# Ranking and scatter of the by-source edge order split into an early column range and a remaining range

A Trainium2 kernel in raw Bass, reviewed for correctness before it was run.

## The reference

~~~python
import numpy as np
import jax
import jax.numpy as jnp
def _softmax(x, axis=-1):
    return jax.nn.softmax(x, axis=axis)
def _gelu(x):
    return jax.nn.gelu(x, approximate=True)
def _silu(x):
    return jax.nn.silu(x)
def _sigmoid(x):
    return jax.nn.sigmoid(x)
def _layernorm(x, axis=-1, eps=1e-05):
    m = jnp.mean(x, axis=axis, keepdims=True)
    v = jnp.var(x, axis=axis, keepdims=True)
    return (x - m) / jnp.sqrt(v + eps)
def _scatter_add(tgt, idx, src, axis=0):
    return tgt.at[idx].add(src)
def _segment_sum(src, seg, n):
    return jax.ops.segment_sum(src, seg, n)
kernel_name = 'mk_gnn_resnorm_d4_gnn_r16_85355c'
def setup_inputs(seed: int=0):
    np.random.seed(seed)
    _w = jnp.asarray
    def _rec_inputs():
        import jax
        import jax.numpy as jnp
        _gk = jax.random.key(seed)
        x = -0.0005121 + 1.001 * jax.random.normal(jax.random.fold_in(_gk, 1), (3125, 64), jnp.float32)
        _s = jax.random.randint(jax.random.fold_in(_gk, 2), (50000,), 0, 3125, jnp.int32)
        _d = jax.random.randint(jax.random.fold_in(_gk, 3), (50000,), 0, 3125, jnp.int32)
        _loop = jnp.arange(3125, dtype=jnp.int32)
        src = jnp.concatenate([_s, _d, _loop])
        dst = jnp.concatenate([_d, _s, _loop])
        _o = jnp.argsort(dst, stable=True)
        src = src[_o]
        dst = dst[_o]
        edge_attr_16 = 0.000196303 + 1.00016 * jax.random.normal(jax.random.fold_in(_gk, 11), (103125, 16), jnp.float32)
        edge_attr_64 = 1.36993e-05 + 0.999972 * jax.random.normal(jax.random.fold_in(_gk, 12), (103125, 64), jnp.float32)
        edge_attr_9 = 0.000739051 + 0.999958 * jax.random.normal(jax.random.fold_in(_gk, 13), (103125, 9), jnp.float32)
        return (x, src, dst, edge_attr_16, edge_attr_64, edge_attr_9)
    x, src, dst, edge_attr_16, edge_attr_64, edge_attr_9 = _rec_inputs()
    def _L0_gnn_setup():
        import jax, jax.numpy as jnp
        import numpy as np
        N = 3125
        E = 50000
        IN_NF = 64
        HID = 128
        OUT_NF = 64
        L = 4
        EH = HID // 2
        C = 1.0
        def _w(k, shape):
            return jax.random.normal(k, shape, dtype=jnp.float32) / np.sqrt(shape[-2]).astype(np.float32)
        key = jax.random.key(seed)
        ks = jax.random.split(key, 10)
        h = jax.random.normal(ks[0], (N, IN_NF), dtype=jnp.float32)
        edges = jax.random.randint(ks[1], (2, E), 0, N, dtype=jnp.int32)
        return {'h': h, 'edges': edges, 'W_in': _w(ks[2], (IN_NF, HID)), 'b_in': jnp.zeros((HID,), jnp.float32), 'eW1': _w(ks[3], (L, 2 * HID, EH)), 'eb1': jnp.zeros((L, EH), jnp.float32), 'eW2': _w(ks[4], (L, EH, EH)), 'eb2': jnp.zeros((L, EH), jnp.float32), 'nW1': _w(ks[5], (L, HID + EH, HID)), 'nb1': jnp.zeros((L, HID), jnp.float32), 'nW2': _w(ks[6], (L, HID, HID)), 'nb2': jnp.zeros((L, HID), jnp.float32), 'W_out': _w(ks[7], (HID, OUT_NF)), 'b_out': jnp.zeros((OUT_NF,), jnp.float32)}
    _L0_gnn_all = _L0_gnn_setup()
    _L0_gnn_in = {k: v for k, v in _L0_gnn_all.items() if k in ('W_in', 'b_in', 'eW1', 'eb1', 'eW2', 'eb2', 'nW1', 'nb1', 'nW2', 'nb2', 'W_out', 'b_out')}
    del _L0_gnn_all
    def _L1_gnn_setup():
        import jax, jax.numpy as jnp
        import numpy as np
        N, E = (625, 20000)
        D, S, HE = (64, 9, 64)
        H, DQK, DV = (8, 16, 16)
        OK, OV = (H * DQK, H * DV)
        EPS_BN = 1e-05
        def tensor_product(x_e, sh, w, C):
            acc = sh[:, 0:1] * (x_e @ C[:, 0, :])
            for s in range(1, S):
                acc = acc + sh[:, s:s + 1] * (x_e @ C[:, s, :])
            return acc * w
        def mlp2(x, w1, b1, w2, b2):
            return jax.nn.relu(x @ w1 + b1) @ w2 + b2
        key = jax.random.key(seed)
        ks = jax.random.split(key, 20)
        g = lambda k, shape, fan: jax.random.normal(k, shape, jnp.float32) / np.float32(np.sqrt(fan))
        return {'tfn_features': jax.random.normal(ks[0], (N, D), jnp.float32), 'edge_features': jax.random.normal(ks[1], (E, HE), jnp.float32), 'edge_sh': jax.random.normal(ks[2], (E, S), jnp.float32), 'Wq': g(ks[3], (D, OK), D), 'Cqk': g(ks[4], (D, S, OK), D * S), 'Cv': g(ks[5], (D, S, OV), D * S), 'k_w1': g(ks[6], (HE, HE), HE), 'k_b1': jnp.zeros((HE,), jnp.float32), 'k_w2': g(ks[7], (HE, OK), HE), 'k_b2': jnp.zeros((OK,), jnp.float32), 'v_w1': g(ks[8], (HE, HE), HE), 'v_b1': jnp.zeros((HE,), jnp.float32), 'v_w2': g(ks[9], (HE, OV), HE), 'v_b2': jnp.zeros((OV,), jnp.float32), 'W_out': g(ks[10], (OV, D), OV), 'W_self': g(ks[11], (D, D), D), 'gamma': jnp.ones((D,), jnp.float32), 'beta': jnp.zeros((D,), jnp.float32), 'edge_index': jax.random.randint(ks[12], (2, E), 0, N, dtype=jnp.int32)}
    _L1_gnn_all = _L1_gnn_setup()
    _L1_gnn_in = {k: v for k, v in _L1_gnn_all.items() if k in ('Wq', 'Cqk', 'Cv', 'k_w1', 'k_b1', 'k_w2', 'k_b2', 'v_w1', 'v_b1', 'v_w2', 'v_b2', 'W_out', 'W_self', 'gamma', 'beta')}
    del _L1_gnn_all
    def _L2_gnn_setup():
        import jax, jax.numpy as jnp
        import numpy as np
        N_NODES = 6250
        N_EDGES = 100000
        HIDDEN = 64
        EDGE_DIM = 16
        key = jax.random.key(seed)
        ks = jax.random.split(key, 9)
        x = jax.random.normal(ks[0], (N_NODES, HIDDEN), dtype=jnp.float32)
        edge_index = jax.random.randint(ks[1], (2, N_EDGES), 0, N_NODES, dtype=jnp.int32)
        edge_attr = jax.random.normal(ks[2], (N_EDGES, EDGE_DIM), dtype=jnp.float32)
        s1 = 1.0 / np.sqrt(HIDDEN * 2 + EDGE_DIM)
        s2 = 1.0 / np.sqrt(HIDDEN)
        s3 = 1.0 / np.sqrt(HIDDEN * 2)
        W1 = jax.random.uniform(ks[3], (HIDDEN * 2 + EDGE_DIM, HIDDEN), jnp.float32, -s1, s1)
        b1 = jax.random.uniform(ks[4], (HIDDEN,), jnp.float32, -s1, s1)
        W2 = jax.random.uniform(ks[5], (HIDDEN, HIDDEN), jnp.float32, -s2, s2)
        b2 = jax.random.uniform(ks[6], (HIDDEN,), jnp.float32, -s2, s2)
        W3 = jax.random.uniform(ks[7], (HIDDEN * 2, HIDDEN), jnp.float32, -s3, s3)
        b3 = jax.random.uniform(ks[8], (HIDDEN,), jnp.float32, -s3, s3)
        return {'x': x, 'edge_index': edge_index, 'edge_attr': edge_attr, 'W1': W1, 'b1': b1, 'W2': W2, 'b2': b2, 'W3': W3, 'b3': b3}
    _L2_gnn_all = _L2_gnn_setup()
    _L2_gnn_in = {k: v for k, v in _L2_gnn_all.items() if k in ('W1', 'b1', 'W2', 'b2', 'W3', 'b3')}
    del _L2_gnn_all
    def _L3_gnn_setup():
        import jax, jax.numpy as jnp
        import numpy as np
        N_NODES = 6250
        N_EDGES = 100000
        D_FEAT = 64
        key = jax.random.key(seed)
        k1, k2 = jax.random.split(key)
        x = jax.random.normal(k1, (N_NODES, D_FEAT), dtype=jnp.float32)
        edge_index = jax.random.randint(k2, (2, N_EDGES), 0, N_NODES, dtype=jnp.int64)
        return {'x': x, 'edge_index': edge_index}
    _L3_gnn_all = _L3_gnn_setup()
    _L3_gnn_in = {k: v for k, v in _L3_gnn_all.items() if k in ()}
    del _L3_gnn_all
    return {'x': x, 'src': src, 'dst': dst, 'edge_attr_16': edge_attr_16, 'edge_attr_64': edge_attr_64, 'edge_attr_9': edge_attr_9, 'L0_gnn_W_in': _L0_gnn_in['W_in'], 'L0_gnn_b_in': _L0_gnn_in['b_in'], 'L0_gnn_eW1': _L0_gnn_in['eW1'], 'L0_gnn_eb1': _L0_gnn_in['eb1'], 'L0_gnn_eW2': _L0_gnn_in['eW2'], 'L0_gnn_eb2': _L0_gnn_in['eb2'], 'L0_gnn_nW1': _L0_gnn_in['nW1'], 'L0_gnn_nb1': _L0_gnn_in['nb1'], 'L0_gnn_nW2': _L0_gnn_in['nW2'], 'L0_gnn_nb2': _L0_gnn_in['nb2'], 'L0_gnn_W_out': _L0_gnn_in['W_out'], 'L0_gnn_b_out': _L0_gnn_in['b_out'], 'L1_gnn_Wq': _L1_gnn_in['Wq'], 'L1_gnn_Cqk': _L1_gnn_in['Cqk'], 'L1_gnn_Cv': _L1_gnn_in['Cv'], 'L1_gnn_k_w1': _L1_gnn_in['k_w1'], 'L1_gnn_k_b1': _L1_gnn_in['k_b1'], 'L1_gnn_k_w2': _L1_gnn_in['k_w2'], 'L1_gnn_k_b2': _L1_gnn_in['k_b2'], 'L1_gnn_v_w1': _L1_gnn_in['v_w1'], 'L1_gnn_v_b1': _L1_gnn_in['v_b1'], 'L1_gnn_v_w2': _L1_gnn_in['v_w2'], 'L1_gnn_v_b2': _L1_gnn_in['v_b2'], 'L1_gnn_W_out': _L1_gnn_in['W_out'], 'L1_gnn_W_self': _L1_gnn_in['W_self'], 'L1_gnn_gamma': _L1_gnn_in['gamma'], 'L1_gnn_beta': _L1_gnn_in['beta'], 'L2_gnn_W1': _L2_gnn_in['W1'], 'L2_gnn_b1': _L2_gnn_in['b1'], 'L2_gnn_W2': _L2_gnn_in['W2'], 'L2_gnn_b2': _L2_gnn_in['b2'], 'L2_gnn_W3': _L2_gnn_in['W3'], 'L2_gnn_b3': _L2_gnn_in['b3']}
def reference(x, src, dst, edge_attr_16, edge_attr_64, edge_attr_9, L0_gnn_W_in, L0_gnn_b_in, L0_gnn_eW1, L0_gnn_eb1, L0_gnn_eW2, L0_gnn_eb2, L0_gnn_nW1, L0_gnn_nb1, L0_gnn_nW2, L0_gnn_nb2, L0_gnn_W_out, L0_gnn_b_out, L1_gnn_Wq, L1_gnn_Cqk, L1_gnn_Cv, L1_gnn_k_w1, L1_gnn_k_b1, L1_gnn_k_w2, L1_gnn_k_b2, L1_gnn_v_w1, L1_gnn_v_b1, L1_gnn_v_w2, L1_gnn_v_b2, L1_gnn_W_out, L1_gnn_W_self, L1_gnn_gamma, L1_gnn_beta, L2_gnn_W1, L2_gnn_b1, L2_gnn_W2, L2_gnn_b2, L2_gnn_W3, L2_gnn_b3):
    import jax
    import jax.numpy as jnp
    def _L0_gnn_ref(h, edges, W_in, b_in, eW1, eb1, eW2, eb2, nW1, nb1, nW2, nb2, W_out, b_out):
        import jax, jax.numpy as jnp
        import numpy as np
        N = 3125
        E = 50000
        IN_NF = 64
        HID = 128
        OUT_NF = 64
        L = 4
        EH = HID // 2
        C = 1.0
        def _w(k, shape):
            return jax.random.normal(k, shape, dtype=jnp.float32) / np.sqrt(shape[-2]).astype(np.float32)
        row, col = (edges[0], edges[1])
        h = h @ W_in + b_in
        def layer(hc, p):
            w1, b1, w2, b2, m1, c1, m2, c2 = p
            m = jnp.concatenate([hc[row], hc[col]], axis=1)
            m = jax.nn.silu(m @ w1 + b1)
            m = jax.nn.silu(m @ w2 + b2)
            agg = jax.ops.segment_sum(m, row, num_segments=N) * C
            z = jnp.concatenate([hc, agg], axis=1)
            z = jax.nn.silu(z @ m1 + c1)
            z = z @ m2 + c2
            return (hc + z, None)
        h, _ = jax.lax.scan(layer, h, (eW1, eb1, eW2, eb2, nW1, nb1, nW2, nb2))
        return h @ W_out + b_out
    def _L1_gnn_ref(tfn_features, edge_features, edge_sh, Wq, Cqk, Cv, k_w1, k_b1, k_w2, k_b2, v_w1, v_b1, v_w2, v_b2, W_out, W_self, gamma, beta, edge_index):
        import jax, jax.numpy as jnp
        import numpy as np
        N, E = (625, 20000)
        D, S, HE = (64, 9, 64)
        H, DQK, DV = (8, 16, 16)
        OK, OV = (H * DQK, H * DV)
        EPS_BN = 1e-05
        def tensor_product(x_e, sh, w, C):
            acc = sh[:, 0:1] * (x_e @ C[:, 0, :])
            for s in range(1, S):
                acc = acc + sh[:, s:s + 1] * (x_e @ C[:, s, :])
            return acc * w
        def mlp2(x, w1, b1, w2, b2):
            return jax.nn.relu(x @ w1 + b1) @ w2 + b2
        edge_dst, edge_src = (edge_index[0], edge_index[1])
        n = tfn_features.shape[0]
        q = (tfn_features @ Wq).reshape(n, H, DQK)
        x_dst = tfn_features[edge_dst]
        wk = mlp2(edge_features, k_w1, k_b1, k_w2, k_b2)
        wv = mlp2(edge_features, v_w1, v_b1, v_w2, v_b2)
        k = tensor_product(x_dst, edge_sh, wk, Cqk).reshape(-1, H, DQK)
        v = tensor_product(x_dst, edge_sh, wv, Cv).reshape(-1, H, DV)
        attn = jnp.einsum('ehd,ehd->eh', q[edge_src], k)
        amax = jax.ops.segment_max(attn, edge_src, num_segments=n)
        ex = jnp.exp(attn - amax[edge_src])
        denom = jax.ops.segment_sum(ex, edge_src, num_segments=n)
        alpha = ex / (denom[edge_src] + 1e-16)
        upd = jax.ops.segment_sum(v * alpha[..., None], edge_src, num_segments=n)
        upd = upd.reshape(n, OV) @ W_out
        out = tfn_features @ W_self + upd
        mu = out.mean(axis=0)
        var = out.var(axis=0)
        return (out - mu) * jax.lax.rsqrt(var + EPS_BN) * gamma + beta
    def _L2_gnn_ref(x, edge_index, edge_attr, W1, b1, W2, b2, W3, b3):
        import jax, jax.numpy as jnp
        import numpy as np
        N_NODES = 6250
        N_EDGES = 100000
        HIDDEN = 64
        EDGE_DIM = 16
        src, dst = (edge_index[0], edge_index[1])
        m_in = jnp.concatenate([x[src], x[dst], edge_attr], axis=-1)
        h = jax.nn.silu(m_in @ W1 + b1)
        messages = jax.nn.silu(h @ W2 + b2)
        agg = jax.ops.segment_sum(messages, dst, num_segments=x.shape[0])
        node_in = jnp.concatenate([x, agg], axis=-1)
        return jax.nn.silu(node_in @ W3 + b3)
    def _L3_gnn_ref(x, edge_index):
        import jax, jax.numpy as jnp
        import numpy as np
        N_NODES = 6250
        N_EDGES = 100000
        D_FEAT = 64
        from_, to_ = (edge_index[0], edge_index[1])
        n = x.shape[0]
        deg = jax.ops.segment_sum(jnp.ones_like(to_, dtype=x.dtype), to_, num_segments=n)
        deg_inv = jnp.where(deg > 0, 1.0 / jnp.sqrt(deg), 0.0)
        norm = deg_inv[from_] * deg_inv[to_]
        m_j = norm[:, None] * x[from_]
        out = jax.ops.segment_sum(m_j, to_, num_segments=n)
        return out
    edge_index = jnp.stack([src, dst])
    x = _layernorm(x + _L0_gnn_ref(x, edge_index, L0_gnn_W_in, L0_gnn_b_in, L0_gnn_eW1, L0_gnn_eb1, L0_gnn_eW2, L0_gnn_eb2, L0_gnn_nW1, L0_gnn_nb1, L0_gnn_nW2, L0_gnn_nb2, L0_gnn_W_out, L0_gnn_b_out), axis=-1)
    x = _layernorm(x + _L1_gnn_ref(x, edge_attr_64, edge_attr_9, L1_gnn_Wq, L1_gnn_Cqk, L1_gnn_Cv, L1_gnn_k_w1, L1_gnn_k_b1, L1_gnn_k_w2, L1_gnn_k_b2, L1_gnn_v_w1, L1_gnn_v_b1, L1_gnn_v_w2, L1_gnn_v_b2, L1_gnn_W_out, L1_gnn_W_self, L1_gnn_gamma, L1_gnn_beta, edge_index), axis=-1)
    x = _layernorm(x + _L2_gnn_ref(x, edge_index, edge_attr_16, L2_gnn_W1, L2_gnn_b1, L2_gnn_W2, L2_gnn_b2, L2_gnn_W3, L2_gnn_b3), axis=-1)
    x = _layernorm(x + _L3_gnn_ref(x, edge_index), axis=-1)
    return x
_drawn_inputs = setup_inputs
def setup_inputs(seed=0):
    import zlib
    import numpy as np
    out = dict(_drawn_inputs(seed))
    spreads = {'L0_gnn_b_in': (0.0, 0.1),
     'L0_gnn_eb1': (0.0, 0.1),
     'L0_gnn_eb2': (0.0, 0.1),
     'L0_gnn_nb1': (0.0, 0.499),
     'L0_gnn_nb2': (0.0, 0.368),
     'L0_gnn_b_out': (0.0, 0.8),
     'L1_gnn_k_b1': (0.0, 0.1),
     'L1_gnn_k_b2': (0.0, 0.1),
     'L1_gnn_v_b1': (0.0, 0.1),
     'L1_gnn_v_b2': (0.0, 0.1),
     'L1_gnn_gamma': (1.0, 0.2),
     'L1_gnn_beta': (0.0, 0.1)}
    factors = {}
    for name, (base, spread) in spreads.items():
        noise = np.random.default_rng([zlib.crc32(name.encode()), seed]).standard_normal(out[name].shape)
        drawn = base * np.exp(spread * noise) if base else spread * noise
        out[name] = jnp.asarray(drawn.astype(out[name].dtype))
    for name, factor in factors.items():
        out[name] = (out[name] * factor).astype(out[name].dtype)
    return out
~~~

## The kernel before

This version passed the check below.

Parts that the change does not touch are left out, as marked.

~~~python
from contextlib import ExitStack
import concourse.bass as bass
from concourse import mybir
ALU = mybir.AluOpType
ACT = mybir.ActivationFunctionType
AX = mybir.AxisListType
F32 = mybir.dt.float32
BF16 = mybir.dt.bfloat16
I32 = mybir.dt.int32
P = 128
N = 3125
NE = 103125
NB = -(-N // P)
NPAD = NB * P
W = 8
EC = -(-NE // P)
ETAIL = NE - (P - 1) * EC
SC = 13
WHOLE = ((0, P - 16), (P - 16, P - 1))
LEAD = 2
FC = 62
assert EC % SC == 0 and EC % FC == 0
def groups(per):
    return -(-((NE + NB * (per * P - 1)) // (per * P)) * per // W) * W // per
GT = 4
GE = GT * P
PER = {"s": 1, "d": 1}
TILES = {o: groups(PER[o]) * PER[o] for o in "sd"}
G = TILES["d"] // GT
D = 64
HID = 128
LAYERS = 4
AHEAD = 4
CH = 5
CHN = CH * P
HALF = CHN // 2
NCH = NB // CH
BIG = 1.0e30
NOKEY = 255
A, S = 16, 9
H, HD = 8, 16
OKV = 2 * H * HD
F_OTHER, F_KEY, F_SH, F_ATTR = 0, 1, 2, 2 + S
F_NODE = F_ATTR + A
FD = F_NODE + 1
WD = OKV + FD
CHUNK = -(-TILES["d"] // (2 * (LAYERS - 1) * GT)) * GT
KC = (S - 1) * D // P
XW = D + OKV
assert KC * P == (S - 1) * D
SQ = 4
DQ = P // SQ
assert D == 2 * DQ and KC * SQ == 2 * (S - 1)
AW = H * (HD + 1) + 1
EC8 = -(-EC // W) * W
KQ = 16
MQ = TILES["d"] // KQ
LQ = MQ * P
assert MQ * KQ == TILES["d"] and KQ * H == P
class Signal:
    def __init__(self, nc, ctx, name):
        self.sem = ctx.enter_context(nc.semaphore("s_" + name))
# ... lines 63 to 66 left out
class Turn:
# ... lines 68 to 73 left out
    def i(self, s):
        return self.t - s if self.fixed else self.t * self.u + (self.j - s)
    def buf(self, s, n=2):
        return (self.j - s) % n
    def uses(self, s, n=2):
        return (self.t - s) // n + 1 if self.fixed else self.t * (self.u // n) + (self.j - s) // n + 1
def turns(eng, n, depth, lead, body, unroll=2):
    total = n + depth
# ... lines 82 to 93 left out
def build(nc, x_in, src_in, dst_in, ea16, ea64, ea9, L0_W_in, L0_b_in, L0_eW1, L0_eb1, L0_eW2, L0_eb2, L0_nW1,
# ... lines 95 to 97 left out
    with ExitStack() as ctx:
# ... lines 99 to 103 left out
        def sb(name, shape, dt=F32):
            return ctx.enter_context(nc.sbuf_tensor(name, shape, dt))
        def dram(name, shape, dt=F32):
            return nc.dram_tensor(name, shape, dt, kind="Internal").ap()
        PS = ctx.enter_context(nc.psum_tensor("psum", [P, 8 * 512], F32))
# ... lines 109 to 122 left out
        def col(ap):
            return ap.rearrange("(p a) -> p a", a=1)
        def halves(lo):
            return PS[:, lo * 512:(lo + 2) * 512].rearrange("p (k n) -> p k n", k=2)[:, :, 0:HALF]
        ident = sb("ident", [P, P])
        lane = sb("lane", [P, 1])
        node_iota = sb("node_iota", [P, P])
        ones = sb("ones", [P, P])
        before = sb("before", [P, P])
# ... lines 132 to 141 left out
        def constants_pool():
            iota_done.at(pool.iota(node_iota[:], [[1, P]], base=0, channel_multiplier=0, allow_small_or_imprecise_dtypes=True))
            iota_done.at(pool.iota(lane[:], [[0, 1]], base=0, channel_multiplier=1, allow_small_or_imprecise_dtypes=True))
        def constants_dve():
            dve.memset(ones[:], 1.0)
            dve.memset(onesb[:], 1.0)
            dve.wait_ge(iota_done.sem, iota_done.n)
            step(dve.tensor_scalar(ident[:], node_iota[:], lane[:, 0:1], None, ALU.is_equal))
            patterns.at(dve.tensor_scalar(table[:, :, F_OTHER], table[:, :, F_OTHER], lane[:, 0:1], float(NB), ALU.add, ALU.mult))
            dve.tensor_scalar(before[:], node_iota[:], lane[:, 0:1], None, ALU.is_gt)
            dve.tensor_scalar(real[:], lane[:], float(N - (NB - 1) * P), None, ALU.is_lt)
            dve.tensor_copy(is_part[:], ident[0:3, 0:3])
        constants_pool()
        def split_work(name, n_, alloc):
            return (alloc(name + "_hi", [3, n_], BF16)[:], alloc(name + "_mid", [3, n_], BF16)[:],
                    alloc(name + "_low", [3, n_])[:], alloc(name + "_left", [3, n_])[:])
        def split_bias(row3, parts3, work):
            hi, mid, low, left = work
            step(dve.tensor_copy(hi, row3))
            step(dve.tensor_tensor(left, row3, hi, ALU.subtract))
            step(dve.tensor_copy(mid, left))
            step(dve.tensor_tensor(low, left, mid, ALU.subtract))
            step(dve.tensor_scalar(left, hi, is_part[:, 0:1], None, ALU.mult))
            step(dve.scalar_tensor_tensor(left, mid, is_part[:, 1:2], left, ALU.mult, ALU.add))
            step(dve.scalar_tensor_tensor(parts3, low, is_part[:, 2:3], left, ALU.mult, ALU.add))
        slots, keyrow, gidx, key, blk = {}, {}, {}, {}, {}
        for o in "sd":
            slots[o] = dram(f"slots_{o}", [TILES[o] * P, 2 if o == "s" else WD])
            keyrow[o] = dram(f"keyrow_{o}", [TILES[o] * P], BF16)
            gidx[o] = sb(f"gidx_{o}", [P, TILES[o]], I32)
            key[o] = sb(f"key_{o}", [P, TILES[o]])
            blk[o] = sb(f"blk_{o}", [1, -(-TILES[o] // (PER[o] * P)) * P], I32)
        xn = sb("xn", [P, NB, D])
        xT = sb("xT", [D, NPAD])
# ... lines 176 to 196 left out
        c1 = sb("c1", [HID, 1])
        m2 = sb("m2", [HID, HID])
        c2 = sb("c2", [HID, 1])
        pre = ctx.enter_context(ExitStack())
        def tmp(name, shape, dt=F32):
            return pre.enter_context(nc.sbuf_tensor(name, shape, dt))
        NG = EC // FC
        src = tmp("src", [P, EC], I32)
        dst = tmp("dst", [P, EC], I32)
        bucket8 = tmp("bucket", [P, EC8])
        bucket = bucket8[:, 0:EC]
        member = tmp("member", [P, EC])
        onesw8 = tmp("onesw", [P, EC8])
        onesw = onesw8[:, 0:EC]
        rank8 = tmp("rank", [P, EC8])
        rank = rank8[:, 0:EC]
        pos8 = tmp("pos", [P, EC8])
        pos = pos8[:, 0:EC]
        ibuf = tmp("ibuf", [P, EC], I32)
        row = {o: tmp(f"row_{o}", [P, EC], I32) for o in "sd"}
        rec_s = tmp("rec_s", [P, EC, 2])
        low_d = tmp("low_d", [P, EC], I32)
        pattern = tmp("pattern", [P, WD])
        tile_ends = tmp("tile_ends", [1, NB], I32)
        table = tmp("table", [P, TILES["s"], 2])
        rows_d = tmp("rows_d", [P, 4, FC, FD])
        sh_in = [tmp(f"sh_in{j}", [P, FC, S]) for j in range(2)]
        attr_in = [tmp(f"attr_in{j}", [P, FC, A]) for j in range(2)]
        cnt = tmp("cnt", [P, NB])
        first = tmp("first", [P, NB])
        itot = tmp("itot", [P, NB], I32)
        ngr = tmp("ngr", [P, NB])
        gend = tmp("gend", [P, NB])
        hit = tmp("hit", [P, 7, NB])
        gb = tmp("gb", [P, 7])
        gcol = tmp("gcol", [P, 7])
        keyt = tmp("keyt", [P, 8 * P], BF16)
        EW = 4
        kvw1 = tmp("kvw1", [D, 2 * D])
        kvb1 = tmp("kvb1", [P, 1])
        kvw2 = tmp("kvw2", [P, OKV])
        kvb2r = tmp("kvb2r", [3, OKV])
        kvb2 = tmp("kvb2", [3, OKV], BF16)
        kvb2w = split_work("kvb2w", OKV, tmp)
        hi8, lo8, node8, pos8 = bucket8, pos8, onesw8, rank8
        node_bc = [hT[:, j * W * P:(j + 1) * W * P] for j in range(2)]
        oh_loT = hT[:, 2 * W * P:3 * W * P]
        sorting = ctx.enter_context(ExitStack())
        def ts(name, shape, dt=F32):
            return sorting.enter_context(nc.sbuf_tensor(name, shape, dt))
        lot = ts("lot", [P, 7 * P], BF16)
        nodet = ts("nodet", [P, 7 * P])
        oh_lo = [ts(f"oh_lo{j}", [P, W, P], BF16) for j in range(2)]
        oh_hi = [ts(f"oh_hi{j}", [P, W, NB], BF16) for j in range(2)]
        lo_bc = [ts(f"lo_bc{j}", [P, W * P], BF16) for j in range(2)]
        snap = [ts(f"snap{j}", [P, (W + 1) * NB]) for j in range(2)]
        nodec = ts("nodec", [P, W])
        ties = [ts(f"ties{j}", [P, W]) for j in range(2)]
        tied = ts("tied", [P, W, P], BF16)
        iota_ps, earlier = bank[2][:, 0:P], bank[2][:, P:2 * P]
        chosen = ts("chosen", [P, W, NB])
# ... lines 258 to 262 left out
        def edges_dve():
            emptied.at(dve.memset(src[:], NB * P))
            emptied.at(dve.memset(dst[:], NB * P))
            dve.memset(onesw[:], 1.0)
            emptied.at(dve.memset(kvw2[:], 0.0))
            emptied.at(dve.memset(xn[:], 0.0))
            dve.memset(w2[:], 0.0)
            step(dve.memset(table[:], 0.0))
            patterns.at(dve.memset(table[:, :, F_KEY], float(NOKEY)))
        def edges_sp():
            sp.wait_ge(emptied.sem, 2)
# ... lines 274 to 306 left out
        dve.wait_ge(src_in_done.sem, src_in_done.n)
        totals, gb_done, gb_rows, rec_set, row_set = sig("totals"), sig("gb"), sig("gb_rows"), sig("rec_set"), sig("row_set")
        def count_dve(mine):
            step(dve.tensor_scalar(ibuf[:], mine[:], 7, None, ALU.logical_shift_right))
            step(dve.tensor_copy(bucket[:], ibuf[:]))
            for b in range(NB):
                step(dve.tensor_scalar(member[:], bucket[:], node_iota[:, b:b + 1], 0.0, ALU.is_equal, ALU.add, accum_out=cnt[:, b:b + 1]))
        def offsets_pe():
            pe.wait_ge(done.sem, done.n)
            pe.matmul(bank[4][:, 0:NB], ones[:], cnt[:], start=True, stop=True)
            totals.at(pe.matmul(bank[5][:, 0:NB], before[:], cnt[:], start=True, stop=True))
        def offsets_dve(o):
            size, GC = PER[o] * P, -(-TILES[o] // (PER[o] * P))
            dve.wait_ge(totals.sem, totals.n)
            step(dve.tensor_scalar(itot[:], bank[4][:, 0:NB], float(size - 1), None, ALU.add))
            step(dve.tensor_scalar(itot[:], itot[:], size.bit_length() - 1, None, ALU.logical_shift_right))
            step(dve.tensor_copy(ngr[:], itot[:]))
            step(dve.tensor_tensor_scan(gend[:], ones[:, 0:NB], ngr[:], 0.0, ALU.mult, ALU.add))
            step(dve.tensor_tensor(first[:], gend[:], ngr[:], ALU.subtract))
            step(dve.tensor_scalar(first[:], first[:], float(size), -1.0, ALU.mult, ALU.add))
            step(dve.tensor_tensor(first[:], first[:], bank[5][:, 0:NB], ALU.add))
            dve.wait_ge(iota_done.sem, iota_done.n)
            for h in range(GC):
                step(dve.tensor_scalar(hit[:, h, :], gend[:], gcol[:, h:h + 1], None, ALU.is_le))
            gb_done.at(dve.tensor_reduce(gb[:, 0:GC], hit[:, 0:GC, 0:NB - 1], AX.X, ALU.add))
        def blocks_pe(o):
            pe.wait_ge(gb_done.sem, gb_done.n)
            for h in range(-(-TILES[o] // (PER[o] * P))):
                ins = pe.matmul(PS[0:1, 6 * 512 + h * P:6 * 512 + (h + 1) * P], gb[:, h:h + 1], ident[:], start=True, stop=True)
            gb_rows.at(ins)
        places_ready, placed = [], sig("placed")
        ranked = [rank, pos]
        def ranks_s_dve():
            for b in range(NB):
                r = ranked[b % 2]
                step(dve.tensor_scalar(member[:], bucket[:], node_iota[:, b:b + 1], None, ALU.is_equal))
                if b >= 2:
                    dve.wait_ge(placed.sem, placed.n + b - 1)
                step(dve.tensor_tensor_scan(r[:], onesw[:], member[:], first[:, b:b + 1], ALU.mult, ALU.add))
                step(dve.tensor_tensor(r[:], r[:], member[:], ALU.mult))
                places_ready.append(done.n)
        def ranks_s_pe():
            for b in range(NB):
                pe.wait_ge(done.sem, places_ready[b])
                pe.nop(nofuse=True)
                for lo, hi in ((0, 512), (512, EC)):
                    ins = pe.matmul(PS[:, lo:hi], ident[:], ranked[b % 2][:, lo:hi], start=b == 0, stop=b == NB - 1)
                placed.at(ins)
            dve.wait_ge(placed.sem, placed.n)
        def rows_of_dve(o, at):
            n = TILES[o]
            GC = -(-n // (PER[o] * P))
            step(dve.tensor_copy(ibuf[:], at))
            step(dve.tensor_scalar(row[o][:], ibuf[:], P - 1, None, ALU.bitwise_and))
            step(dve.tensor_scalar(ibuf[:], ibuf[:], 7, None, ALU.logical_shift_right))
            step(dve.scalar_tensor_tensor(rank[:], row[o][:], float(n), ibuf[:], ALU.mult, ALU.add))
            step(dve.tensor_scalar(member[:], bucket[:], float(NB), float(2 * n * P), ALU.is_ge, ALU.mult))
            row_set.at(dve.tensor_tensor(row[o][:], rank[:], member[:], ALU.add))
            dve.wait_ge(gb_rows.sem, gb_rows.n)
            step(dve.tensor_copy(blk[o][:], PS[0:1, 6 * 512:6 * 512 + GC * P]))
        def pattern_d_dve():
            step(dve.memset(pattern[:], 0.0))
            patterns.at(dve.memset(pattern[:, OKV + F_KEY:OKV + F_KEY + 1], float(NOKEY)))
            patterns.at(dve.tensor_scalar(pattern[:, OKV + F_OTHER:OKV + F_OTHER + 1], lane[:, 0:1], float(NB), None, ALU.mult))
            patterns.at(dve.memset(pattern[:, OKV + F_NODE:OKV + F_NODE + 1], -1.0))
        def records_s_dve():
            step(dve.tensor_scalar(ibuf[:], src[:], P - 1, None, ALU.bitwise_and))
            rec_set.at(dve.tensor_copy(rec_s[:, :, F_KEY], ibuf[:]))
            dve.wait_ge(rec_set.sem, rec_set.n)
        def others_s_dve():
            dve.wait_ge(dst_in_done.sem, dst_in_done.n)
            rec_set.at(dve.tensor_copy(rec_s[:, :, F_OTHER], dst[:]))
        def pattern_d_sp():
            sp.wait_ge(patterns.sem, patterns.n)
            sp.nop(nofuse=True)
            filled_d.at(sp.dma_start(wide_rows[:, EC:TILES["d"], :], pattern[:].unsqueeze(1).broadcast_to([P, TILES["d"] - EC, WD])), 16)
        def ends_dve():
            step(dve.tensor_scalar(tile_ends[:], gend[0:1, :], -1.0, 0.0, ALU.add, ALU.max))
        def ends_sp(at):
            sp.wait_ge(done.sem, at)
            sp.wait_ge(filled_d.sem, filled_d.n)
            sp.nop(nofuse=True)
            for b in range(0, NB, CH):
                last = nc.values_load_multi_w_load_instructions(
                    tile_ends[0:1, b:b + CH], engines=[sp.engine], min_val=0, max_val=TILES["d"] - 1,
                    skip_runtime_bounds_check_because="a block's last tile lies before the end of the table")[1]
                for t_ in last:
                    filled_d.at(sp.dma_start(wide_rows[:, bass.ds(t_, 1), :], pattern[:].unsqueeze(1)), 16)
        records_s_dve()
        count_dve(src)
        offsets_pe()
        offsets_dve("s")
        blocks_pe("s")
        others_s_dve()
        ranks_s_dve()
        ranks_s_pe()
        rows_of_dve("s", PS[:, 0:EC])
        rows_s_set = row_set.n
        pattern_d_dve()
        pattern_d_sp()
        dve.wait_ge(weights_in.sem, weights_in.n)
        split_bias(kvb2r[:], kvb2[:], kvb2w)
        biases_split = done.n
        NT8 = EC8 // W
        digits, counted, prefixed, snapped = sig("oh_set"), sig("summed"), sig("pre_done"), sig("silu1")
        turned_lo, gathered, rows_kept = sig("oht_set"), sig("local_done"), sig("keys_copied")
        rows_turned, rows_out = sig("keys_turned"), sig("keys_out")
        lo_in = [sig(f"keys_in{j}") for j in range(2)]
        node_in = [sig(f"feat_in{j}") for j in range(2)]
        def digits_of(k, s_):
            i, j = k.i(s_), k.buf(s_)
            dve.tensor_tensor(oh_hi[j][:], iota_ps[:, 0:NB].unsqueeze(1).broadcast_to([P, W, NB]),
                              hi8[:, bass.ds(i * W, W)].unsqueeze(2).broadcast_to([P, W, NB]), ALU.is_equal)
            dve.tensor_tensor(oh_lo[j][:], iota_ps.unsqueeze(1).broadcast_to([P, W, P]),
                              lo8[:, bass.ds(i * W, W)].unsqueeze(2).broadcast_to([P, W, P]), ALU.is_equal).then_inc(digits.sem, 1)
        def columns_dve():
            step(dve.tensor_scalar(low_d[:], dst[:], P - 1, None, ALU.bitwise_and))
            dve.memset(lo8[:, EC:EC8], 0.0)
            dve.memset(hi8[:, EC:EC8], float(NB))
            dve.memset(node8[:, EC:EC8], float(NPAD))
            dve.tensor_copy(iota_ps, node_iota[:])
            dve.tensor_scalar(earlier, node_iota[:], lane[:, 0:1], None, ALU.is_lt)
            step(dve.memset(oh_lo[0][:], 0.0))
            step(dve.tensor_scalar(ibuf[:], dst[:], 7, None, ALU.logical_shift_right))
            dve.tensor_copy(hi8[:, 0:EC], ibuf[:])
            dve.tensor_copy(lo8[:, 0:EC], low_d[:])
            step(dve.tensor_copy(node8[:, 0:EC], dst[:]))
        def rows_pe():
            pe.wait_ge(done.sem, done.n)
            pe.nop(nofuse=True)
            for lo, of in ((4, lo8), (6, node8)):
                for h in range(0, EC8, P):
                    w = min(P, EC8 - h)
                    ins = pe.transpose(PS[0:w, lo * 512 + h:lo * 512 + h + P], of[:, h:h + w], ident[:])
                rows_turned.at(ins)
        def rows_dve():
            dve.wait_ge(rows_turned.sem, rows_turned.n)
            w = EC8 // P * P
            for lo, to in ((4, lot), (6, nodet)):
                rows_kept.at(dve.tensor_copy(to[:, 0:w], PS[:, lo * 512:lo * 512 + w]))
                rows_kept.at(dve.tensor_copy(to[0:EC8 - w, w:w + P], PS[0:EC8 - w, lo * 512 + w:lo * 512 + w + P]))
        def rows_sp():
            sp.wait_ge(rows_kept.sem, rows_kept.n)
# ... lines 450 to 480 left out
        def first_dve():
            dve.wait_ge(gb_rows.sem, gb_rows.n)
            GC = -(-TILES["d"] // (PER["d"] * P))
            step(dve.tensor_copy(blk["d"][:], PS[0:1, 6 * 512:6 * 512 + GC * P]))
            step(dve.tensor_scalar(snap[1][:, W * NB:(W + 1) * NB], first[:], 1.0, None, ALU.add))
        def places_sp():
            def turn(k):
# ... lines 488 to 498 left out
        def places_pe():
            pe.wait_ge(done.sem, done.n)
            def turn(k):
# ... lines 502 to 511 left out
                if k.live(1):
# ... lines 513 to 516 left out
                    pe.nop(nofuse=True)
                    pe.matmul(bank[4][:, 0:(W + 1) * NB], ident[:], snap[1 - j][:, W * NB:(W + 1) * NB].unsqueeze(1).broadcast_to([P, W + 1, NB]),
                              start=True, stop=True, skip_group_check=True)
                    for t in range(W):
# ... lines 521 to 533 left out
        def places_dve():
            def turn(k):
# ... lines 536 to 550 left out
                if k.live(1):
                    i, j = k.i(1), k.buf(1)
                    dve.wait_ge(lo_in[j].sem, lo_in[j].n + k.uses(1) * 16)
                    if k.has(1, 1):
                        dve.wait_ge(gathered.sem, gathered.n + i)
                    dve.tensor_scalar(oh_loT[:], lo_bc[j][:], lane[:, 0:1], None, ALU.is_equal).then_inc(turned_lo.sem, 1)
                    if k.has(1, 1):
                        dve.wait_ge(tie_set.sem, tie_set.n + i)
# ... lines 559 to 561 left out
                    for t in range(W):
                        ins = dve.scalar_tensor_tensor(tied[:, t, :], node_bc[j][:, t * P:(t + 1) * P], nodec[:, t:t + 1], earlier,
                                                       ALU.is_equal, ALU.mult, accum_out=ties[j][:, t:t + 1])
                    ins.then_inc(tie_set.sem, 1)
            turns(dve, NT8, 2, 5, turn)
# ... lines 567 to 594 left out
        step(dve.tensor_copy(ibuf[:], pos8[:, 0:EC]))
        step(dve.tensor_scalar(row["d"][:], ibuf[:], P - 1, None, ALU.bitwise_and))
        step(dve.tensor_scalar(ibuf[:], ibuf[:], 7, None, ALU.logical_shift_right))
        step(dve.scalar_tensor_tensor(rank[:], row["d"][:], float(TILES["d"]), ibuf[:], ALU.mult, ALU.add))
        step(dve.tensor_scalar(member[:], hi8[:, 0:EC], float(NB), float(2 * TILES["d"] * P), ALU.is_ge, ALU.mult))
        row_set.at(dve.tensor_tensor(row["d"][:], rank[:], member[:], ALU.add))
        ends_sp(ends_set)
        sorting.close()
# ... lines 603 to 608 left out
        def transpose_nodes(src_t, dst_t):
            def nodes_pe():
                for i in range(NCH):
# ... lines 612 to 614 left out
                    for b in range(CH):
                        at = i % 2 * 1024 + b * P
                        ins = pe.transpose(PS[0:D, at:at + P], src_t[:, i * CH + b, :], ident[:])
                    ins.then_inc(turned.sem, 1)
            def nodes_act():
# ... lines 620 to 725 left out
                    ins = pe.matmul(bank[k][:, 0:HALF], w_in[:], xT[:, i * CHN + k * HALF:i * CHN + (k + 1) * HALF], start=True, stop=True)
                ins.then_inc(product.sem, 1)
        def h_act():
            for i in range(NCH):
                act.wait_ge(product.sem, product.n + i + 1)
                act.activation(hT[:, i * CHN:(i + 1) * CHN].rearrange("p (k n) -> p k n", k=2), halves(0), ACT.Identity,
                               bias=b_in[:, 0:1]).then_inc(evicted.sem, 1)
        h_pe()
        h_act()
        product.n += NCH
        evicted.n += NCH
        meet()
        first_products()
        nf = -(-EC // EW)
        namesf = ("e_turned", "e_turnT", "e_first", "e_relu", "e_second", "e_out")
        e_turned, e_turnT, e_first, e_relu, e_second, e_out = (sig(x) for x in namesf)
        e_loaded = [sig(f"e_loaded{j}") for j in range(AHEAD)]
        loads = [len(WHOLE) + (min(i * EW, EC - EW) < ETAIL) for i in range(nf)]
        def first_column(i):
            return min(i * EW, EC - EW)
        scattered = [sig(f"scattered{j}") for j in range(2)]
        feats_in = [sig(f"feats_in{j}") for j in range(2)]
        fields_set = sig("fields_set")
        rec_in = sig("rec_in")
        e_gone = [sig(f"e_gone{j}") for j in range(AHEAD)]
        def group_dmas(g):
            return 2 * len(WHOLE) + (2 if ETAIL > g * FC else 0)
        def scatter_s_pool():
            pool.wait_ge(filled_s.sem, filled_s.n)
            pool.wait_ge(rec_set.sem, rec_set.n)
            pool.wait_ge(row_set.sem, rows_s_set)
            pool.nop(nofuse=True)
            for c in range(EC):
                j = c // SC % 2
                if c % SC == 0 and c >= 2 * SC:
                    pool.wait_ge(scattered[j].sem, scattered[j].n)
                    pool.nop(nofuse=True)
                if c >= 2 * LEAD and c % LEAD == 0:
                    pool.wait_ge(described.sem, described.n - LEAD)
                    pool.nop(nofuse=True)
                scattered[j].at(pool.indirect_dma_start(
                    slots["s"], bass.IndirectOffsetOnAxis(ap=row["s"][:, c:c + 1], axis=0), rec_s[:, c, :], None,
                    bounds_check=TILES["s"] * P - 1, oob_is_err=False, engine_sem=described.sem), 16)
                described.n += 1
        def scatter_d_pool():
            pool.wait_ge(filled_d.sem, filled_d.n)
            pool.wait_ge(row_set.sem, row_set.n)
            pool.nop(nofuse=True)
            for i in range(nf):
                j, c0 = i % AHEAD, first_column(i)
                pool.wait_ge(e_out.sem, i + 1)
                pool.wait_ge(rec_in.sem, i + 1)
                pool.nop(nofuse=True)
                for t in range(i * EW - c0, EW):
                    e_gone[j].at(pool.indirect_dma_start(
                        slots["d"], bass.IndirectOffsetOnAxis(ap=row["d"][:, c0 + t:c0 + t + 1], axis=0),
                        eo[j][:, t, :], None, bounds_check=TILES["d"] * P - 1, oob_is_err=False), 16)
        def rows_gone(eng, i):
            eng.wait_ge(e_gone[i % AHEAD].sem, 16 * EW * (i // AHEAD + 1))
        def records_dve(i):
            j, c0 = i % AHEAD, first_column(i)
            if i >= AHEAD:
                rows_gone(dve, i - AHEAD)
            ring = c0 % (4 * FC)
            rec_in.at(dve.tensor_copy(eo[j][:, :, OKV:WD], rows_d[:].rearrange("p j c r -> p (j c) r")[:, ring:ring + EW, :]))
# ... lines 791 to 794 left out
        def fields_dve(g):
            j, cols = g % 4, slice(g * FC, (g + 1) * FC)
            fields_set.at(dve.tensor_copy(rows_d[:, j, :, F_OTHER], src[:, cols]))
            fields_set.at(dve.tensor_copy(rows_d[:, j, :, F_KEY], low_d[:, cols]))
            fields_set.at(dve.tensor_copy(rows_d[:, j, :, F_NODE], dst[:, cols]))
            dve.wait_ge(feats_in[g % 2].sem, sum(16 * group_dmas(h) for h in range(g % 2, g + 1, 2)))
            fields_set.at(dve.tensor_copy(rows_d[:, j, :, F_SH:F_SH + S], sh_in[g % 2][:]))
            fields_set.at(dve.tensor_copy(rows_d[:, j, :, F_ATTR:F_ATTR + A], attr_in[g % 2][:]))
        def features_sp(g):
            j, c0 = g % 2, g * FC
            if g >= 2:
                sp.wait_ge(fields_set.sem, 5 * (g - 1))
                sp.nop(nofuse=True)
            tail = min(ETAIL - c0, FC)
            for to, in_ in ((sh_in[j], ea9), (attr_in[j], ea16)):
                for p0, p1 in WHOLE:
# ... lines 811 to 827 left out
        def keys_pe(o, at):
# ... lines 829 to 831 left out
            for h in range(n // P):
                pe.transpose(PS[:, 4 * 512 + h * P:4 * 512 + (h + 1) * P], key[o][:, h * P:(h + 1) * P], ident[:])
            w = n // P * P
            keys_turned.at(pe.transpose(PS[0:n - w, 4 * 512 + w:4 * 512 + w + P], key[o][:, w:n], ident[:]))
        def keys_dve(o, to):
            n = TILES[o]
# ... lines 838 to 851 left out
        def factor_pe():
            pe.wait_ge(done.sem, biases_split)
            pe.wait_ge(weights_in.sem, weights_in.n)
            def turn(k):
                if k.t == keys_at:
                    keys_pe("s", table_kept)
                if k.live(5):
                    i, j = k.i(5), k.buf(5)
                    lo = 2 + 4 * j
                    pe.wait_ge(e_relu.sem, e_relu.n + i + 1)
                    if k.has(5, 2):
                        pe.wait_ge(e_out.sem, e_out.n + i - 1)
                    for h in range(2):
                        pe.matmul(bank[lo + h][:, :], onesb[:], kvb2[:].unsqueeze(1).broadcast_to([3, 2, OKV]), start=True, stop=True)
                    for t in range(EW):
                        ins = pe.matmul(PS[:, lo * 512 + t * OKV:lo * 512 + (t + 1) * OKV], ehid[j][:, t * P:(t + 1) * P], kvw2[:],
                                        start=False, stop=True, skip_group_check=True)
                    ins.then_inc(e_second.sem, 1)
# ... lines 870 to 875 left out
                if k.live(3):
# ... lines 877 to 881 left out
                    for t in range(EW):
                        ins = pe.transpose(bank[0][0:D, t * P:(t + 1) * P], ein[j][:, t * D:(t + 1) * D], ident[:])
                    ins.then_inc(e_turned.sem, 1)
            turns(pe, nf, 5, nf + 5, turn, AHEAD)
        def factor_act():
            act.wait_ge(weights_in.sem, weights_in.n)
            act.wait_ge(row_set.sem, row_set.n)
            act.nop(nofuse=True)
            def turn(k):
                if k.live(0):
# ... lines 892 to 896 left out
                    for p0, p1 in WHOLE:
                        act.dma_start(ein[j][p0:p1, :], ea64[p0 * EC:p1 * EC, :].rearrange("(p c) f -> p c f", c=EC)[:, c0:c0 + EW, :].rearrange(
                            "p c f -> p (c f)")).then_inc(e_loaded[j].sem, 16)
                    tail = min(ETAIL - c0, EW)
                    if tail > 0:
                        act.dma_start(ein[j][P - 1:P, 0:tail * D], ea64[(P - 1) * EC + c0:(P - 1) * EC + c0 + tail, :].rearrange(
                            "(a c) f -> a (c f)", a=1)).then_inc(e_loaded[j].sem, 16)
                if k.live(5):
                    i, j = k.i(5), k.buf(5, AHEAD)
                    lo = 2 + 4 * k.buf(5)
                    act.wait_ge(e_second.sem, e_second.n + i + 1)
                    if k.has(5, AHEAD):
                        rows_gone(act, i - AHEAD)
                    act.copy(eo[j][:, :, 0:OKV], PS[:, lo * 512:lo * 512 + EW * OKV].rearrange("p (t f) -> p t f", f=OKV)).then_inc(e_out.sem, 1)
                if k.live(4):
                    i, j = k.i(4), k.buf(4)
# ... lines 913 to 956 left out
        def net_buffers(of):
            stack = ctx.enter_context(ExitStack())
            def nb(name, shape, dt=F32):
                return stack.enter_context(nc.sbuf_tensor(f"{name}_{of}", shape, dt))
# ... lines 961 to 965 left out
        chunk = [chunks.enter_context(nc.sbuf_tensor(f"chunk{j}", [P, CHUNK, FD], F32)) for j in range(2)]
        turnedc = [chunks.enter_context(nc.sbuf_tensor(f"turnedc{j}", [GT * FD, CHUNK // GT * P], F32)) for j in range(2)]
        qst_b = chunks.enter_context(nc.sbuf_tensor("qst_b", [P, CH, D], F32))
        def edge_messages(o, local, feature=None, opening={}):
# ... lines 970 to 1084 left out
            def messages_dve():
                def turn(k):
# ... lines 1087 to 1091 left out
                    if k.live(3):
                        i, j = k.i(3), k.buf(3)
                        dve.wait_ge(keys_in[j].sem, keys_in[j].n + k.uses(3) * 16)
                        if k.has(3, 1):
                            dve.wait_ge(local_done.sem, local_done.n + i)
                        dve.tensor_scalar(oht[:], kr[j][:], lane[:, 0:1], None, ALU.is_equal).then_inc(oht_set.sem, 1)
                    if k.live(5):
                        i, j = k.i(5), k.buf(5)
                        if k.has(5, 2):
                            dve.wait_ge(summed.sem, summed.n + i - 1)
                        dve.tensor_tensor(
                            ohs[j][:], node_iota[:].unsqueeze(1).broadcast_to([P, W, P]),
                            key[o][:, bass.ds(i * W, W)].unsqueeze(2).broadcast_to([P, W, P]), ALU.is_equal).then_inc(oh_set.sem, 1)
                    if k.live(6):
                        i, j = k.i(6), k.buf(6)
# ... lines 1107 to 1382 left out
        def t1(name, shape, dt=F32):
            return ctx1.enter_context(nc.sbuf_tensor(name, shape, dt))
# ... lines 1385 to 1444 left out
        yst = [lasts.enter_context(nc.sbuf_tensor(f"yst{j}", [P, 2, OKV], F32)) for j in range(2)]
        NY = -(-NB // 2)
# ... lines 1447 to 1473 left out
        def y_dve():
            for m in range(NY):
                j, n_ = m % 2, of_step(m)
                dve.wait_ge(y_formed.sem, y_formed.n + m + 1)
                if m >= 2:
                    dve.wait_ge(y_out[j].sem, y_out[j].n + 16 * (m // 2))
                dve.tensor_copy(yst[j][:, 0:n_, :], bank[4 + j][:, 0:n_ * OKV].rearrange("p (b f) -> p b f", f=OKV)).then_inc(y_kept.sem, 1)
        def y_sp():
            for m in range(NY):
                j, n_ = m % 2, of_step(m)
                sp.wait_ge(y_kept.sem, y_kept.n + m + 1)
                sp.nop(nofuse=True)
                sp.dma_start(xr2[2 * m * P:(2 * m + n_) * P, D:XW].rearrange("(b p) f -> p b f", p=P), yst[j][:, 0:n_, :]).then_inc(y_out[j].sem, 16)
            for j in range(2):
                sp.wait_ge(y_out[j].sem, y_out[j].n + 16 * len(range(j, NY, 2)))
# ... lines 1489 to 1502 left out
        def t2(name, shape, dt=F32):
            return loop1.enter_context(nc.sbuf_tensor(name, shape, dt))
# ... lines 1505 to 1621 left out
        def logits_dve():
# ... lines 1623 to 1648 left out
            def turn(k):
# ... lines 1650 to 1666 left out
                if k.live(2):
                    j = k.buf(2)
                    dve.wait_ge(keys_in1[j].sem, keys_in1[j].n + k.uses(2) * 16)
                    upto(dve, "q_here", k, 2, 2)
                    dve.tensor_scalar(oht1[j], kr[j][:, 0:GE], lane[:, 0:1], None, ALU.is_equal).then_inc(s1["oht1_set"].sem, 1)
                if k.live(3):
                    i, j = k.i(3), k.buf(3)
# ... lines 1674 to 1702 left out
        def t4(name, shape, dt=F32):
            return loop3.enter_context(nc.sbuf_tensor(name, shape, dt))
# ... lines 1705 to 1820 left out
        def t3(name, shape, dt=F32):
            return loop2.enter_context(nc.sbuf_tensor(name, shape, dt))
# ... lines 1823 to 1880 left out
        def sums_dve():
            def turn(k):
                if k.live(1):
                    i, j = k.i(1), k.buf(1)
                    upto(dve, "summed1", k, 1, 2)
                    dve.tensor_tensor(
                        ohs2[j][:], node_iota[:].unsqueeze(1).broadcast_to([P, W, P]),
                        key["d"][:, bass.ds(i * W, W)].unsqueeze(2).broadcast_to([P, W, P]), ALU.is_equal).then_inc(s1["oh1_set"].sem, 1)
                if k.live(3):
                    i, j = k.i(3), k.buf(3)
# ... lines 1891 to 2100 left out
        def conv_dve():
            def turn(k):
# ... lines 2103 to 2107 left out
                if k.live(3):
# ... lines 2109 to 2111 left out
                    dve.tensor_tensor(
                        ohs[b][:], node_iota[:].unsqueeze(1).broadcast_to([P, W, P]),
                        key["d"][:, bass.ds(i * W, W)].unsqueeze(2).broadcast_to([P, W, P]), ALU.is_equal).then_inc(oh_set.sem, 1)
                if k.live(4):
                    i, j = k.i(4), k.buf(4)
# ... lines 2117 to 2147 left out
IN = ["x", "src", "dst", "edge_attr_16", "edge_attr_64", "edge_attr_9",
# ... lines 2149 to 2153 left out
def kernel(**inputs):
# ... lines 2155 to 2159 left out
    for name in IN:
        a = np.ascontiguousarray(inputs[name])
        arrays["in_" + name] = a
        args.append(nc.dram_tensor("in_" + name, a.shape, mybir.dt.from_np(a.dtype), kind="ExternalInput").ap())
    args.append(nc.dram_tensor("out_0", (N, D), F32, kind="ExternalOutput").ap())
# ... lines 2165 to 2168 left out
~~~

## The change

The by-source ranks of the 806 edge columns are computed in two passes, first columns 0 to 103 and then the other 702. The running count of each of the 25 buckets is carried from the first pass to the second in a new tile, `reached`. The Pool engine may start scattering the early columns' records as soon as their row numbers exist, and waits for the remaining rows only at column `FIRST`. The scatter, which is paced by descriptors, then overlaps most of the ranking on the Vector engine.

~~~diff
--- before.py
+++ after.py
@@ -16,8 +16,9 @@
 EC = -(-NE // P)
 ETAIL = NE - (P - 1) * EC
 SC = 13
 WHOLE = ((0, P - 16), (P - 16, P - 1))
+FIRST = 8 * SC
 LEAD = 2
 FC = 62
 assert EC % SC == 0 and EC % FC == 0
 def groups(per):
@@ -223,8 +224,9 @@
         sh_in = [tmp(f"sh_in{j}", [P, FC, S]) for j in range(2)]
         attr_in = [tmp(f"attr_in{j}", [P, FC, A]) for j in range(2)]
         cnt = tmp("cnt", [P, NB])
         first = tmp("first", [P, NB])
+        reached = tmp("reached", [P, NB])
         itot = tmp("itot", [P, NB], I32)
         ngr = tmp("ngr", [P, NB])
         gend = tmp("gend", [P, NB])
         hit = tmp("hit", [P, 7, NB])
@@ -335,36 +337,44 @@
                 ins = pe.matmul(PS[0:1, 6 * 512 + h * P:6 * 512 + (h + 1) * P], gb[:, h:h + 1], ident[:], start=True, stop=True)
             gb_rows.at(ins)
         places_ready, placed = [], sig("placed")
         ranked = [rank, pos]
-        def ranks_s_dve():
+        early, rest = slice(0, FIRST), slice(FIRST, EC)
+        early_ps, rest_ps = bank[3][:, 0:FIRST], PS[:, 0:EC - FIRST]
+        def ranks_s_dve(cols):
+            places_ready.clear()
             for b in range(NB):
                 r = ranked[b % 2]
-                step(dve.tensor_scalar(member[:], bucket[:], node_iota[:, b:b + 1], None, ALU.is_equal))
+                step(dve.tensor_scalar(member[:, cols], bucket[:, cols], node_iota[:, b:b + 1], None, ALU.is_equal))
                 if b >= 2:
                     dve.wait_ge(placed.sem, placed.n + b - 1)
-                step(dve.tensor_tensor_scan(r[:], onesw[:], member[:], first[:, b:b + 1], ALU.mult, ALU.add))
-                step(dve.tensor_tensor(r[:], r[:], member[:], ALU.mult))
+                before_these = first if cols == early else reached
+                step(dve.tensor_tensor_scan(r[:, cols], onesw[:, cols], member[:, cols], before_these[:, b:b + 1], ALU.mult, ALU.add))
+                if cols == early:
+                    dve.tensor_copy(reached[:, b:b + 1], r[:, FIRST - 1:FIRST])
+                step(dve.tensor_tensor(r[:, cols], r[:, cols], member[:, cols], ALU.mult))
                 places_ready.append(done.n)
-        def ranks_s_pe():
+        def ranks_s_pe(cols, at):
+            n_ = cols.stop - cols.start
             for b in range(NB):
                 pe.wait_ge(done.sem, places_ready[b])
                 pe.nop(nofuse=True)
-                for lo, hi in ((0, 512), (512, EC)):
-                    ins = pe.matmul(PS[:, lo:hi], ident[:], ranked[b % 2][:, lo:hi], start=b == 0, stop=b == NB - 1)
+                for lo in range(0, n_, 512):
+                    hi = min(lo + 512, n_)
+                    ins = pe.matmul(at[:, lo:hi], ident[:], ranked[b % 2][:, cols.start + lo:cols.start + hi], start=b == 0, stop=b == NB - 1)
                 placed.at(ins)
             dve.wait_ge(placed.sem, placed.n)
-        def rows_of_dve(o, at):
-            n = TILES[o]
-            GC = -(-n // (PER[o] * P))
-            step(dve.tensor_copy(ibuf[:], at))
-            step(dve.tensor_scalar(row[o][:], ibuf[:], P - 1, None, ALU.bitwise_and))
-            step(dve.tensor_scalar(ibuf[:], ibuf[:], 7, None, ALU.logical_shift_right))
-            step(dve.scalar_tensor_tensor(rank[:], row[o][:], float(n), ibuf[:], ALU.mult, ALU.add))
-            step(dve.tensor_scalar(member[:], bucket[:], float(NB), float(2 * n * P), ALU.is_ge, ALU.mult))
-            row_set.at(dve.tensor_tensor(row[o][:], rank[:], member[:], ALU.add))
+        def rows_s_dve(at, cols):
+            n = TILES["s"]
+            step(dve.tensor_copy(ibuf[:, cols], at))
+            step(dve.tensor_scalar(row["s"][:, cols], ibuf[:, cols], P - 1, None, ALU.bitwise_and))
+            step(dve.tensor_scalar(ibuf[:, cols], ibuf[:, cols], 7, None, ALU.logical_shift_right))
+            step(dve.scalar_tensor_tensor(rank[:, cols], row["s"][:, cols], float(n), ibuf[:, cols], ALU.mult, ALU.add))
+            step(dve.tensor_scalar(member[:, cols], bucket[:, cols], float(NB), float(2 * n * P), ALU.is_ge, ALU.mult))
+            row_set.at(dve.tensor_tensor(row["s"][:, cols], rank[:, cols], member[:, cols], ALU.add))
+        def blocks_s_dve():
             dve.wait_ge(gb_rows.sem, gb_rows.n)
-            step(dve.tensor_copy(blk[o][:], PS[0:1, 6 * 512:6 * 512 + GC * P]))
+            step(dve.tensor_copy(blk["s"][:], PS[0:1, 6 * 512:6 * 512 + -(-TILES["s"] // (PER["s"] * P)) * P]))
         def pattern_d_dve():
             step(dve.memset(pattern[:], 0.0))
             patterns.at(dve.memset(pattern[:, OKV + F_KEY:OKV + F_KEY + 1], float(NOKEY)))
             patterns.at(dve.tensor_scalar(pattern[:, OKV + F_OTHER:OKV + F_OTHER + 1], lane[:, 0:1], float(NB), None, ALU.mult))
@@ -397,12 +407,17 @@
         offsets_pe()
         offsets_dve("s")
         blocks_pe("s")
         others_s_dve()
-        ranks_s_dve()
-        ranks_s_pe()
-        rows_of_dve("s", PS[:, 0:EC])
+        ranks_s_dve(early)
+        ranks_s_pe(early, early_ps)
+        rows_s_dve(early_ps, early)
+        early_set = row_set.n
+        ranks_s_dve(rest)
+        ranks_s_pe(rest, rest_ps)
+        rows_s_dve(rest_ps, rest)
         rows_s_set = row_set.n
+        blocks_s_dve()
         pattern_d_dve()
         pattern_d_sp()
         dve.wait_ge(weights_in.sem, weights_in.n)
         split_bias(kvb2r[:], kvb2[:], kvb2w)
@@ -752,12 +767,15 @@
             return 2 * len(WHOLE) + (2 if ETAIL > g * FC else 0)
         def scatter_s_pool():
             pool.wait_ge(filled_s.sem, filled_s.n)
             pool.wait_ge(rec_set.sem, rec_set.n)
-            pool.wait_ge(row_set.sem, rows_s_set)
+            pool.wait_ge(row_set.sem, early_set)
             pool.nop(nofuse=True)
             for c in range(EC):
                 j = c // SC % 2
+                if c == FIRST:
+                    pool.wait_ge(row_set.sem, rows_s_set)
+                    pool.nop(nofuse=True)
                 if c % SC == 0 and c >= 2 * SC:
                     pool.wait_ge(scattered[j].sem, scattered[j].n)
                     pool.nop(nofuse=True)
                 if c >= 2 * LEAD and c % LEAD == 0:
~~~

## The check

The check is the build for the chip, then a run in the instruction-level simulator with its race detector on. The run must end, and the outputs must be finite and agree with the reference within bounds. The ways it can end:

A. it passes
B. a data race: two accesses to the same memory (SBUF, PSUM or DRAM) that nothing orders, a PSUM bank conflict among them
C. a semaphore race: a wait that different increments can meet, or an increment or clear that is not ordered with a wait and can change what the wait sees
D. deadlock or hang: instructions wait on each other for ever, whether the build finds the cycle, the simulator stops, or the run times out
E. NaN or inf turns up in an output or on the way
F. wrong values: finite, but they differ from the reference by more than the check allows
G. a read of memory that was never written or still holds another tile's data, or an access out of bounds
H. the build refuses the kernel: no space, an operand or instruction that the hardware rules do not allow, or a check of the builder such as low-precision accumulation
I. the chip stops the program with an error

## The review, before the run

**Sizes.** `EC` is 806, `NB` is 25 and `FIRST` is 104. The early matmul covers 104 columns of bank 3. The rest covers 702 columns, cut at 512 into banks 0 and 1. No matmul crosses a bank, and each bank gets `start` at b = 0 and `stop` at b = 24. `slice` objects compare by value, so `cols == early` selects the right branch.

**Numerics.** `first` already includes the -1, and the early scan ends with the inclusive count in column 103. That value is saved before the multiplication by `member`, and the second scan starts from it. This equals one scan over 806 columns. Padding edges still get row 0 plus `2 * n * P` and fall outside `bounds_check`.

**`placed`.**
- In the first pass `placed.n` is 0, and DVE waits for b - 1 before it reuses `ranked[b % 2]`. That means PE has finished trip b - 2.
- PE then brings the count to 25, and DVE waits for 25 before reading bank 3.
- The second pass waits for 25 + b - 1, which is consistent.
- `places_ready.clear()` runs after the first `ranks_s_pe` has used its list.

**`row_set`.** DVE is the only incrementer: early makes 1, rest makes 2, and the by-destination rows make 3. Pool waits for `early_set` = 1, and for `rows_s_set` = 2 at c = 104. Later users take the final count. No wait can be met by a different increment, and no shown DVE wait in the ranking depends on the scatter, so no cycle appears.

**Pool against DVE.** While Pool reads `row["s"][:, c:c+1]` for c below 104, DVE writes only columns from 104 up. `rec_s` is complete because of the `rec_set` wait. The last early operation, the `row_set.at(...)` addition, has no wait after it. Its inputs `rank[:, 0:104]` and `member[:, 0:104]` are disjoint from what the second pass writes.

**PSUM.** The shown code has no concurrent user of bank 3. The totals use banks 4 and 5, the block rows start at bank 6, and `iota_ps` in bank 2 is written later. DVE's read of `early_ps` is a `step`, so it ends before PE gets the first `rest` count.

**`reached`.** It is read only in the second pass, after many `step` waits. Completion on DVE is in order, and the kernel already relies on that in `columns_dve`. The tile costs 100 bytes per partition, so space is unlikely to be a problem.

**Least trust: the new copy inside the early loop.** The order is `step(scan -> r)`, then `dve.tensor_copy(reached[:, b:b + 1], r[:, FIRST - 1:FIRST])` with no `step`, then `step(dve.tensor_tensor(r[:, cols], r[:, cols], member[:, cols], ALU.mult))`.

The copy reads column 103 of `r`. The multiplication overwrites columns 0 to 103, including that column, and nothing between the two waits for the copy. The `step` after the multiplication comes too late to order the pair. It happens in all 25 trips of the early pass.

This is a write after a read on one engine. The Trainium skill's page "VectorE: DVE Perf Modes" shows only that a read after a write on the same engine needs a semaphore, so real silicon may well be safe here. The question is whether the detector treats DVE program order as ordering.

The kernel suggests that it does not. In `records_s_dve` a copy reads `ibuf`, and the next line is `dve.wait_ge(rec_set.sem, rec_set.n)`. The only DVE hazard that wait can close is `count_dve` overwriting `ibuf`, which is the same kind of pair. In `places_dve`, DVE also waits on its own `tie_set` before the next trip. The new copy is the one place in the changed code without such a wait.

If the detector accepts in-order reads before writes, everything else checked above holds and the version passes.

Chances: A 36%, B 55%, C 1%, D 2%, E 0.5%, F 2%, G 1%, H 2%, I 0.5%.

Forecast: B

## The result

The version failed with a data race.

~~~text
RaceCondition: Single-core race (core 0)
WRITE(rank) without proper synchronization with prior op READ(rank) which is DVE instruction #63, but this WRITE is only synchronized with DVE instructions through #62.
Prior Instruction I-205 : DVE TensorCopy wait:S[s_dve_step]>=46 out=[dt.float32@reached_set:[[25, 128], [1, 1]]] in=[dt.float32@rank_set+103:[[808, 128], [1, 1]]] 
Current Instruction I-206 : DVE TensorTensor out=[dt.float32@rank_set:[[808, 128], [1, 104]]] in=[dt.float32@rank_set:[[808, 128], [1, 104]], dt.float32@member_set:[[806, 128], [1, 104]]] op=AluOpType.mult  update:S[s_dve_step]++1
~~~

## The repair

A later version passed the same check. Against the failing version:

~~~diff
--- before.py
+++ after.py
@@ -344,19 +344,19 @@
             places_ready.clear()
             for b in range(NB):
                 r = ranked[b % 2]
                 step(dve.tensor_scalar(member[:, cols], bucket[:, cols], node_iota[:, b:b + 1], None, ALU.is_equal))
                 if b >= 2:
                     dve.wait_ge(placed.sem, placed.n + b - 1)
                 before_these = first if cols == early else reached
                 step(dve.tensor_tensor_scan(r[:, cols], onesw[:, cols], member[:, cols], before_these[:, b:b + 1], ALU.mult, ALU.add))
                 if cols == early:
-                    dve.tensor_copy(reached[:, b:b + 1], r[:, FIRST - 1:FIRST])
+                    step(dve.tensor_copy(reached[:, b:b + 1], r[:, FIRST - 1:FIRST]))
                 step(dve.tensor_tensor(r[:, cols], r[:, cols], member[:, cols], ALU.mult))
                 places_ready.append(done.n)
         def ranks_s_pe(cols, at):
             n_ = cols.stop - cols.start
             for b in range(NB):
                 pe.wait_ge(done.sem, places_ready[b])
                 pe.nop(nofuse=True)
                 for lo in range(0, n_, 512):
                     hi = min(lo + 512, n_)
~~~

## Why

The fault lies in three consecutive DVE operations of the early pass in `ranks_s_dve`. The scan is issued as `step(dve.tensor_tensor_scan(r[:, cols], ...))`. The new line `dve.tensor_copy(reached[:, b:b + 1], r[:, FIRST - 1:FIRST])` follows without `step`. Then comes `step(dve.tensor_tensor(r[:, cols], r[:, cols], member[:, cols], ALU.mult))`.

The copy reads column `FIRST - 1` = 103 of `r`. The multiplication writes `r` in place over columns 0 to 103, so it overwrites the element that the copy reads. This is a write after a read on one engine.

The tool's message matches these lines. The prior instruction is the TensorCopy, reading `rank_set+103`. The row pitch of 808 in its access pattern is `EC8`, which is 806 rounded up to a multiple of 8. The current instruction is the TensorTensor with `op=AluOpType.mult`, writing 104 elements per partition of `rank_set`.

The copy's output is `reached_set` with no offset, which is column 0. Since `reached[:, b:b + 1]` is the output, this is trip b = 0, and `ranked[0]` is `rank`. The reported race therefore comes at the first trip. The same three lines run in all 25 early trips.

The semaphores show why the pair is unordered. The copy carries `wait:S[s_dve_step]>=46`, and it carries no update of its own. The multiplication is printed with an update of `s_dve_step` and no wait. The tool says the write is synchronised "only" through DVE instruction #62, while the copy is #63. The natural reading is that #62 is the scan that the copy waited for. The helper `step` is not printed, so that reading rests on the waits and updates in the message.

The `step` around the multiplication does not help. Its increment and the wait after it come once the multiplication is done, so they order later instructions against it. They do not hold the multiplication back until the copy has finished reading.

The repair changes one line to `step(dve.tensor_copy(reached[:, b:b + 1], r[:, FIRST - 1:FIRST]))`. The copy now signals its completion, and DVE waits for that before the multiplication starts. The read of column 103 is then truly ordered before the overwrite, so this is a cure for the hazard the checker models and does not merely hide it.

The extra increment does no damage to the rest. `places_ready.append(done.n)` still comes after the multiplication's `step`, so PE's waits move up with the count.

The repaired version differs in no other line and passed. The split of the columns, the carry through `reached`, the counts on `placed` and `row_set`, the use of bank 3 and the earlier Pool scatter therefore all passed the check with this one line changed.

The evidence does not settle whether the copy could ever have returned a wrong value. The simulator stopped on the ordering rule, and no wrong number was shown.

## On a chip

No harm on a chip is shown. The Trainium skill's page "VectorE: DVE Perf Modes" reports measured stale data for a read after a write on one engine with no wait between. This pair is a write after a one-element read in an in-order queue, so silicon may well get it right, but nothing shown measures that case.

## The review in hindsight

The review named the fault and chose the right letter. The deciding step was to ask of the new copy what separates its read from the next write: "nothing between the two waits for the copy. The `step` after the multiplication comes too late to order the pair."

It then looked for the detector's rule in code that already passed. It found `dve.wait_ge(rec_set.sem, rec_set.n)` in `records_s_dve`, a DVE wait on a DVE increment whose only visible use is to let `ibuf` be overwritten. That is the same kind of pair, and it supported the forecast well.

Its separate finding that `reached` itself is safe in the second pass was not put to the test: the failing run stopped at the first trip, and the repair puts the copy in a `step`, which orders the write of `reached` as well. The result contradicts no step of the review.

## What to carry to other kernels

When an operation is inserted between two steps of a chain that rewrites its buffer in place, check the new reader against the next writer as well as against the producer. The race detector here does not take program order on the Vector engine as ordering for a write after a read, so check that a wait which covers the reader's completion stands before the overwrite. An increment attached to the overwriting instruction comes too late. Waits of an engine on its own semaphore in code that passed can hint at which orderings the checker expects.
